# A change to a kernel

A Trainium2 kernel in Tile. Each change is traced through the code before it is run; then its result is given, and at the end why.

## The inputs

From the reference program:

~~~python
kernel_name = 'mk_flamingo_gated_d4_seqx_r8_c29ca9'
~~~

The reference program's inputs, by name, type and shape:

~~~text
x: float32 [16, 56, 256]
ctx_512: float32 [16, 1500, 64]
g_xattn: float32 [4]
g_ffn: float32 [4]
L0_xattn_Wq: float32 [256, 256]
L0_xattn_Wkv_expand: float32 [512, 64]
L0_xattn_Wout: float32 [256, 256]
L0_ffn_Wg: float32 [16, 256]
L0_ffn_W1: float32 [16, 176, 256]
L0_ffn_W2: float32 [16, 256, 176]
L0_ffn_W3: float32 [16, 176, 256]
L0_ffn_W1s: float32 [352, 256]
L0_ffn_W2s: float32 [256, 352]
L0_ffn_W3s: float32 [352, 256]
L1_xattn_Wq: float32 [2048, 256]
L1_xattn_w_kc_q: float32 [16, 128, 192]
L1_xattn_w_kc_kv: float32 [16, 128, 64]
L1_xattn_W_qr: float32 [16, 192, 64]
L1_xattn_W_kr: float32 [16, 64, 64]
L1_xattn_Wo: float32 [256, 2048]
L1_ffn_weight: float8_e4m3fn [256, 256]
L1_ffn_weight_scale: float32 []
L1_ffn_input_scale: bfloat16 []
L2_xattn_Wq: float32 [2048, 256]
L2_xattn_w_kc_q: float32 [16, 128, 192]
L2_xattn_w_kc_kv: float32 [16, 128, 64]
L2_xattn_W_qr: float32 [16, 192, 64]
L2_xattn_W_kr: float32 [16, 64, 64]
L2_xattn_Wo: float32 [256, 2048]
L2_ffn_router_w: float32 [256, 8]
L2_ffn_gate_w: float32 [8, 256, 512]
L2_ffn_up_w: float32 [8, 256, 512]
L2_ffn_down_w: float32 [8, 512, 256]
L3_xattn_Wq: float32 [2048, 256]
L3_xattn_w_kc_q: float32 [16, 128, 192]
L3_xattn_w_kc_kv: float32 [16, 128, 64]
L3_xattn_W_qr: float32 [16, 192, 64]
L3_xattn_W_kr: float32 [16, 64, 64]
L3_xattn_Wo: float32 [256, 2048]
L3_ffn_router_w: float32 [16, 256]
L3_ffn_expert_bias: float32 [16]
L3_ffn_gate_proj: float32 [16, 256, 224]
L3_ffn_up_proj: float32 [16, 256, 224]
L3_ffn_down_proj: float32 [16, 224, 256]
~~~

## The kernel

This version passes the check below. Parts that the changes do not touch are left out, as marked.

~~~python
from contextlib import ExitStack, contextmanager
import numpy as np
import concourse.bass as bass
import concourse.tile as tile
from concourse import mybir
from concourse._compat import with_exitstack
from concourse.masks import make_identity
F32 = mybir.dt.float32
BF16 = mybir.dt.bfloat16
I32 = mybir.dt.int32
U8 = mybir.dt.uint8
AF = mybir.ActivationFunctionType
ALU = mybir.AluOpType
AX = mybir.AxisListType
PSUM = bass.MemoryType.PSUM
B, S, D = 16, 56, 256
L, DC = 1500, 64
H = 16
TP = 2 * S
NT = B // 2
KP, KC = 125, 12
DQ = 192
QT = 128
# ... lines 24 to 36 left out
def flamingo_kernel(ctx: ExitStack, tc: tile.TileContext, d: dict, out: bass.AP):
# ... lines 38 to 40 left out
    const = ctx.enter_context(tc.tile_pool(name="const", bufs=1))
    wpool = ctx.enter_context(tc.tile_pool(name="wpool", bufs=2))
    stat = ctx.enter_context(tc.tile_pool(name="stat", bufs=2))
    psm = ctx.enter_context(tc.tile_pool(name="psm", bufs=2, space=PSUM))
    in_order = tc.keep_in_program_order
    def misc():
        return psm.tile([128, 512], F32, tag="m", name="m_ps")
# ... lines 48 to 56 left out
    ident = const.tile([128, 128], F32, name="ident")
# ... lines 58 to 61 left out
    xnT = const.tile([128, 2, NT, TP], F32, name="xnT")
# ... lines 63 to 66 left out
    def occupy(n, ps=None):
        ps = misc() if ps is None else ps
        for _ in range(n):
# ... lines 70 to 74 left out
    def inverse_root(pool, var, n=1):
        v = pool.tile([TP, 2, n], F32, name="v")
        half = pool.tile([TP, n], I32, name="halfbits")
        y = pool.tile([TP, n], F32, name="y")
        in_order(nc.vector.tensor_scalar(v[:, 0], var, EPS, None, ALU.add))
        in_order(nc.vector.tensor_scalar(half, v[:, 0].bitcast(I32), 1, None, ALU.logical_shift_right))
        in_order(nc.vector.tensor_scalar(y.bitcast(I32), half, -1.0, float(0x5F3759DF), ALU.mult, ALU.add))
        in_order(nc.vector.tensor_scalar(v[:, 0], v[:, 0], -0.5, None, ALU.mult))
        for i in range(3):
            if n == 1:
                in_order(nc.vector.tensor_scalar(v[:, 1], y, y, v[:, 0], ALU.mult, ALU.mult))
            else:
                in_order(nc.vector.tensor_tensor(v[:, 1], y, y, ALU.mult))
                in_order(nc.vector.tensor_tensor(v[:, 1], v[:, 1], v[:, 0], ALU.mult))
            in_order(nc.vector.scalar_tensor_tensor(y, v[:, 1], 1.5, y, ALU.add, ALU.mult))
            if i == 0:
                yield
                yield
                yield
        return y
    def inverse_root_now(pool, var, n):
        root = inverse_root(pool, var, n)
# ... lines 97 to 101 left out
    class Normed:
        def __init__(self, pool):
            self.pool, self.kept = pool, {}
        def stats(self, t):
            if t % 2 == 0:
                self.st = self.pool.tile([TP, 2, 6], F32, name="nst", bufs=4)
                self.mv = self.pool.tile([TP, 2, 2], F32, name="nmv", bufs=4)
            in_order(nc.vector.bn_stats(self.st[:, t % 2, :], x[:, t, :]))
            in_order(nc.vector.bn_aggr(self.mv[:, t % 2, :], self.st[:, t % 2, :]))
        def root(self, t):
            rstd = self.pool.tile([TP, 2], F32, name="nrstd", bufs=4)
            in_order(nc.vector.tensor_scalar(rstd, self.mv[:, :, 1], EPS, None, ALU.add))
            in_order(nc.scalar.activation(rstd, rstd, AF.Sqrt))
            self.kept[t] = self.mv, rstd
        def apply(self, t):
            mv, rstd = self.kept.pop(t)
            self.xn = self.pool.tile([TP, 2, D], F32, name="nxn")
            in_order(nc.vector.reciprocal(rstd, rstd))
            for u in range(2):
                in_order(nc.vector.tensor_scalar(
                    self.xn[:, u, :], x[:, t + u, :], mv[:, u, 0:1], rstd[:, u : u + 1], ALU.subtract, ALU.mult
                ))
        def turn(self, t, o=None):
            ps = misc()[:, 0 : 4 * TP].rearrange("p (k u c) -> p k u c", k=2, u=2)
            for u in range(2):
                for k in range(2):
                    in_order(nc.tensor.transpose(ps[:, k, u, :], self.xn[:, u, k * 128 : (k + 1) * 128], ident[0:TP, 0:TP]))
            in_order(nc.scalar.copy(xnT[:, :, t : t + 2, :] if o is None else o, ps))
    class Next:
        def __init__(self, l):
            self.l, self.whole, self.stack = l, ExitStack(), ExitStack()
            g = self.whole.enter_context(tc.tile_pool(name=f"g{l}", bufs=1, side="right", reuse_waits="tile"))
            self.G = g.tile([128, H // 2, D], F32, name="G")
            self.pool = self.stack.enter_context(tc.tile_pool(name=f"q{l}", bufs=2, side="right", reuse_waits="tile"))
            self.normed = Normed(self.pool)
            self.made = {}
        def absorb(self, *gs, idle=None):
            todo = [absorbing(self.l, g, self.G, self.pool, self.made, in_order) for g in gs]
            while todo:
                todo = [a for a in todo if next(a, self) is not self]
                if todo and idle is not None:
                    occupy(2, idle)
        def tile(self, t):
            n = self.normed
            n.stats(t)
            if t % 2 == 0 and t > 0:
                n.apply(t - 2)
                n.turn(t - 2)
            if t % 2 == 1:
                n.root(t - 1)
            if t == NT - 1:
                n.apply(t - 1)
                n.turn(t - 1)
# ... lines 155 to 169 left out
    def absorbing(l, g, G, pool, made, pin):
# ... lines 171 to 173 left out
        bufs = {1: 8, 2: 5, 3: 8}[l]
# ... lines 175 to 222 left out
        ps = misc()
        for j in range(2):
            pin(nc.tensor.matmul(ps[64 * j : 64 * j + 64, 0:D], wkv[:, j, :], wo[:, j, :], start=True, stop=True))
        pin(nc.scalar.copy(G[:, g, :], ps[:, 0:D]))
    def spread(qT, ps, g, half, engines=(0, 1, 1, 0), pin=lambda i: i):
        pv = ps.rearrange("p (t b s) -> p t b s", t=4, b=2)
        for a in range(2):
            qv = qT[:, 4 * half : 4 * half + 4, :].rearrange("p t (a s h) -> p t a h s", a=2, s=S)[:, :, a, g, :]
            for b in range(2):
                o, i = qv[64 * b : 64 * b + 64], pv[64 * a : 64 * a + 64, :, b, :]
                pin((nc.vector.tensor_copy, nc.scalar.copy)[engines[2 * a + b]](o, i))
    def queries(l, qT, G, pp, made):
        with ExitStack() as st:
            p1 = st.enter_context(tc.tile_pool(name=f"q{l}c", bufs=1, reuse_waits="tile"))
            ps_q = st.enter_context(tc.tile_pool(name=f"q{l}p", bufs=2, space=PSUM, reuse_waits="tile"))
            xT = xnT.rearrange("p k t c -> p k (t c)")
            if l == 2:
                cq = p1.tile([128, 2, S], F32, name="cq")
                sq = p1.tile([128, 2, S], F32, name="sq")
# ... lines 242 to 245 left out
            def project(g, half, M, later=False, engines=(0, 1, 1, 0)):
                pin = in_order if later else (lambda i: i)
                ps = misc()[:, 0 : 4 * TP] if later else ps_q.tile([128, 4 * TP], F32, name="q_ps")
# ... lines 249 to 251 left out
            def project_roped(g, half, M):
                rs = []
                for c in range(3):
# ... lines 255 to 264 left out
                    nc.gpsimd.tensor_tensor(r, r, o, ALU.add)
                    rs.append(r.rearrange("p n s -> p (n s)"))
# ... lines 267 to 281 left out
            for g, half in order:
                if g + 1 >= n and half == (0 if g >= n or l != 2 else 1) and g + 1 < H // 2:
                    for _ in absorbing(l, g + 1, G, pp, made, lambda i: i):
                        pass
# ... lines 286 to 296 left out
    def attention_mha(router, roping):
        with ExitStack() as st:
            ap1 = st.enter_context(tc.tile_pool(name="a0c", bufs=1))
            ap = st.enter_context(tc.tile_pool(name="a0", bufs=2))
            ps_s = st.enter_context(tc.tile_pool(name="a0s", bufs=1, space=PSUM))
            ps_t = st.enter_context(tc.tile_pool(name="a0t", bufs=2, space=PSUM))
            ps_k = st.enter_context(tc.tile_pool(name="a0k", bufs=1, space=PSUM))
# ... lines 304 to 309 left out
            k0 = ap1.tile([TP, NT, DC], F32, name="k0")
# ... lines 311 to 325 left out
            xn = ap1.tile([TP, 4, D], F32, name="xn")
# ... lines 327 to 331 left out
            in_order(nc.gpsimd.tensor_copy(identb, ident))
# ... lines 333 to 337 left out
            router.load_weights()
# ... lines 339 to 342 left out
            for _ in range(6):
                next(clear)
            for half in range(2):
                ps = turns()
                for i in range(4):
                    in_order(nc.tensor.transpose(ps[0:DC, i * TP : (i + 1) * TP], k0[:, 4 * half + i, :], ident[0:TP, 0:TP]))
                o = k0d[:, 8 * half : 8 * half + 8]
                i = bcast(ps[0:DC, 0 : 4 * TP].rearrange("p (n s) -> p n s", s=S), 2, 2)
                in_order(nc.scalar.copy(o, i))
            def keys(t):
# ... lines 353 to 355 left out
                for h in range(4):
                    i = ps[32 * h : 32 * h + 32].rearrange("p q (b s) -> p q b s", b=2)
                    in_order(nc.scalar.copy(kb[32 * h : 32 * h + 32, :, :, h, :], i))
# ... lines 359 to 369 left out
            def norm(half):
                mv = stat.tile([TP, 4, 2], F32, name="mv4")
                st = stat.tile([TP, 4, 6], F32, name="st4")
                for i in range(4):
                    in_order(nc.vector.bn_stats(st[:, i, :], x[:, 4 * half + i, :]))
                    in_order(nc.vector.bn_aggr(mv[:, i, :], st[:, i, :]))
                rstd = inverse_root_now(stat, mv[:, :, 1], 4)
                for i in range(4):
                    in_order(nc.vector.tensor_scalar(
                        xn[:, i, :], x[:, 4 * half + i, :], mv[:, i, 0:1], rstd[:, i : i + 1], ALU.subtract, ALU.mult
                    ))
            def turn_normed(half):
                for k in range(2):
                    ps = (turns, misc)[k]()
                    for i in range(4):
                        in_order(nc.tensor.transpose(ps[:, i * TP : (i + 1) * TP], xn[:, i, k * 128 : (k + 1) * 128], ident[0:TP, 0:TP]))
                    copy = nc.vector.tensor_copy if k == 0 else nc.scalar.copy
                    in_order(copy(xnT[:, k, 4 * half : 4 * half + 4, :].rearrange("p t c -> p (t c)"), ps[:, 0 : 4 * TP]))
            def queries(half):
                for q in range(4):
                    ps = (turns, misc)[q % 2]()[:, 0 : 4 * TP]
                    for k in range(2):
                        in_order(nc.tensor.matmul(
                            ps,
                            wq[:, k, q * 128 : (q + 1) * 128],
                            xnT[:, k, 4 * half : 4 * half + 4, :].rearrange("p t c -> p (t c)"),
# ... lines 396 to 399 left out
            class Pair:
                def __init__(self, t):
                    self.t = t
                def scores(self):
                    t = self.t
                    self.s = []
                    for u in range(2):
# ... lines 407 to 421 left out
                        self.s.append(s[:, 0:448].rearrange("p (h s) -> p h s", s=S))
                def shift(self):
                    self.mx = ap.tile([128, 2, 8], F32, name="mx")
                    self.p = ap.tile([128, 2, 8, S], F32, name="p0")
                    for u in range(2):
                        in_order(nc.vector.tensor_reduce(self.mx[:, u], self.s[u], AX.X, ALU.max))
                        in_order(nc.vector.tensor_tensor(self.p[:, u], self.s[u], bcast(self.mx[:, u], 2, S), ALU.subtract))
                def exps(self):
                    in_order(nc.scalar.activation(self.p, self.p, AF.Exp))
                def turned(self):
                    self.pT = ap.tile([TP, H // 2, 128], F32, name="pT0")
                    for u in range(2):
                        ps = turns()[0:TP, :].rearrange("p (g q) -> p g q", g=4)
                        for g in range(4):
                            in_order(nc.tensor.transpose(ps[:, g, :], self.p[:, u, 2 * g : 2 * g + 2, :].rearrange("p h s -> p (h s)"), ident))
                        copy = nc.scalar.copy if u == 0 else nc.vector.tensor_copy
                        in_order(copy(self.pT[:, 4 * u : 4 * u + 4, :], ps))
                def values(self):
                    self.c = misc()
# ... lines 441 to 451 left out
                def turn_context(self):
                    ps = misc()
                    for k in range(2):
                        in_order(nc.tensor.transpose(ps[:, 128 * k : 128 * k + 128], self.ctx[:, 4 * k : 4 * k + 4].rearrange("p g a c -> p (g a c)"), ident))
                    self.ctxT = ap.tile([128, 2, 2, S], F32, name="ctxT0")
                    in_order(nc.scalar.copy(self.ctxT, ps[:, 0:256].rearrange("p (k b s) -> p k b s", k=2, b=2)[:, :, :, 0:S]))
                def project(self):
                    self.o = misc()[0:TP, 0:D]
                    for k in range(2):
                        in_order(nc.tensor.matmul(self.o, self.ctxT[:, k].rearrange("p b s -> p (b s)"), wo[:, k, :], start=k == 0, stop=k == 1))
                def add(self):
                    in_order(nc.vector.scalar_tensor_tensor(
                        x[:, self.t, :], self.o, gates[0:TP, 0:1], x[:, self.t, :], ALU.mult, ALU.add
                    ))
            batches = [router.token_tiles(t, 2) for t in range(0, NT, 2)]
            def route(i, phase):
                k = i - 4 - "abc".index(phase)
                if k >= 0 and k % 2 == 0 and k // 2 < len(batches):
                    next(batches[k // 2])
            pairs = [Pair(t) for t in range(NT)]
            def at(i):
                return pairs[i] if 0 <= i < NT else None
# ... lines 474 to 480 left out
            for i in range(NT + 2):
                new, turn, last = at(i), at(i - 1), at(i - 2)
                if turn:
                    turn.turned()
                if last:
                    last.turn_context()
# ... lines 487 to 495 left out
                if turn:
                    turn.values()
                if last:
                    last.project()
                if turn:
                    turn.normalize()
                if last:
                    last.add()
# ... lines 504 to 506 left out
                if i + 1 < NT:
                    keys(i + 1)
                    pairs[i + 1].vb = make_values(i + 1)
                route(i, "c")
                route(i, "a")
                route(i, "b")
                route(i, "a")
                route(i, "b")
                if i < 4:
                    roping.rope(i)
                    roping.load(i + 2, nc.sync)
                    for _ in range(5):
                        next(clear, None)
                if i == 4:
# ... lines 521 to 527 stand in the diff
            def keys_again(t):
                kvTs[t] = kp.tile([128, L], F32, name="kvT")
                in_order(nc.sync.dma_start(kvTs[t], turned_kv[t]))
            ap1 = st.enter_context(tc.tile_pool(name=f"a{l}c", bufs=1, reuse_waits="tile"))
            qT = ap1.tile([128, NT, 8 * TP], F32, name="qT")
            G = nxt.G
            kvTs = {}
            kp = st.enter_context(tc.tile_pool(name=f"k{l}", bufs=2, reuse_waits="tile"))
            if l > 1:
                keys_again(0)
            left = queries(l, qT, G, nxt.pool, nxt.made)
            if not left:
                nxt.stack.close()
            for g in range(2 if l < 3 else 0):
                load_absorbed(l + 1, g)
            ap = st.enter_context(tc.tile_pool(name=f"a{l}", bufs=2, reuse_waits="tile"))
            dram_rd = st.enter_context(tc.tile_pool(name=f"a{l}d", bufs=3, space=bass.MemoryType.DRAM))
            ps_s = st.enter_context(tc.tile_pool(name=f"a{l}s", bufs=1, space=PSUM, reuse_waits="tile"))
# ... lines 546 to 551 left out
            nq = 8 * TP // QT
            def keys(t, z):
# ... lines 554 to 559 left out
                ps = misc()
                for c in range(4):
                    in_order(nc.tensor.transpose(
                        ps[:, c * KP : (c + 1) * KP], kv[:, t, 4 * z + c].rearrange("p b e -> p (b e)"), ident[0:KP, 0:KP]
                    ))
                in_order(nc.scalar.copy(kvTs[t][:, z * 4 * KP : (z + 1) * 4 * KP], ps[:, 0 : 4 * KP]))
                if z == 2:
                    in_order(nc.sync.dma_start(turned_kv[t], kvTs[t]))
            class Step:
                def __init__(self, t, j):
                    self.t, self.j = t, j
                def scores(self, z):
                    t, j = self.t, self.j
                    for b, o in enumerate((sp0[z], sp1[:, z, :])):
# ... lines 574 to 604 left out
                def invert(self):
# ... lines 606 to 610 left out
                    in_order(nc.gpsimd.tensor_tensor(d[:, 0:1], d[:, 0:1], d[:, 1:2], ALU.add))
                    in_order(nc.gpsimd.tensor_tensor(d[:, 2:3], d[:, 2:3], d[:, 0:1], ALU.add))
# ... lines 613 to 618 left out
                def turned(self, n):
# ... lines 620 to 622 left out
                    ps = sp0[n - 1] if 1 <= n <= 3 else misc()
                    ps = ps[0:KP, :].rearrange("p (c q) -> p c q", c=4)
                    for c in range(4):
                        k = (4 * z + c) * KP
                        in_order(nc.tensor.transpose(ps[:, c, :], self.p[b][:, k : k + KP], ident))
# ... lines 628 to 630 left out
                    else:
                        in_order(nc.scalar.copy(o, ps))
                def values(self):
                    self.pv = misc()[:, 0:QT]
# ... lines 635 to 639 left out
                def keep(self):
# ... lines 641 to 644 left out
                                cols = slice(lo - self.j * QT, hi - self.j * QT)
                                in_order(nc.vector.tensor_tensor(
                                    ctxs[self.t][64 * a : 64 * a + 64, b, lo - 448 * a : hi - 448 * a],
                                    self.pv[64 * b : 64 * b + 64, cols],
                                    self.rep[64 * b : 64 * b + 64, cols],
                                    ALU.mult,
                                ))
            def project(t):
                ctxT = ctxs.pop(t)
                ps = misc()
                for h in range(H // 2):
                    in_order(nc.tensor.matmul(ps[0:TP, 0:D], ctxT.rearrange("p b (s h) -> p h (b s)", s=S)[:, h, :], G[:, h, :], start=h == 0, stop=h == H // 2 - 1))
                yield
                in_order(nc.vector.scalar_tensor_tensor(x[:, t, :], ps[0:TP, 0:D], gates[0:TP, l : l + 1], x[:, t, :], ALU.mult, ALU.add))
# ... lines 659 to 664 stand in the diff
                return steps[i] if 0 <= i < n else None
            for z in range(3 if l == 1 else 0):
                keys(0, z)
            after = iter(())
            for k in range(n + 2):
                new, turn, val = at(k), at(k - 1), at(k - 2)
                if new:
                    if new.j == 0:
                        ctxs[new.t] = ap.tile([128, 2, H // 2 * S], F32, name="ctxT")
                    for z in range(3):
                        new.scores(z)
                        new.maxima0(z)
                    if new.t + 1 < NT and new.j in (2, 3, 4):
                        keys(new.t + 1, new.j - 2)
                next(after, None)
# ... lines 680 to 682 left out
                next(after, None)
                next(after, None)
                if val:
                    val.values()
                    val.keep()
                for i in range(6):
                    if new and i == 2:
                        new.exps1()
                        new.invert()
                    if turn:
                        turn.turned(i)
                if k == 0:
                    if left:
                        left.pop(0)(engines=(0, 0, 0, 0))
                        left.pop(0)(engines=(0, 0, 0, 0))
                    occupy(8 if l != 2 else 24)
                elif left:
                    left.pop(0)()
                    if not left:
                        nxt.stack.close()
                if behind and k >= nq:
                    next(behind, None)
                if val and val.j == nq - 1:
# ... lines 706 to 713 stand in the diff
            self.cos = pool.tile([KP, KC, DC], F32, name="cos")
            self.sin = pool.tile([KP, KC, DC], F32, name="sin")
        def load(self, t, queue, pool=None):
            if t == 0:
                in_order(queue.dma_start(self.cos, d["cos_k"]))
                in_order(queue.dma_start(self.sin, d["sin_k"]))
            self.raw[t] = (pool or self.pool).tile([KP, 2, KC, DC], F32, name="raw", bufs=2)
            in_order(queue.dma_start(self.raw[t], d["ctx"][2 * t : 2 * t + 2].rearrange("b (p c) e -> p b c e", c=KC)))
        def parts(self, t):
            hd = DC // 2
            raw = self.raw.pop(t)
            o = kv[:, t].rearrange("p c b e -> p b c e")
            in_order(nc.gpsimd.tensor_tensor(o, raw, bcast(self.cos, 1, 2), ALU.mult))
            yield
            for h in range(2):
# ... lines 729 to 731 left out
                in_order(nc.gpsimd.tensor_tensor(o[:, :, :, mine], o[:, :, :, mine], rot, ALU.add))
                yield
        def rope(self, t):
            for _ in self.parts(t):
                pass
        def rest(self, st):
            late = st.enter_context(tc.tile_pool(name="rope2", bufs=1, reuse_waits="tile"))
            for t in range(6, NT):
                self.load(t, nc.sync, late)
            for t in range(4, NT):
                yield from self.parts(t)
    class Router:
        def __init__(self, l, keep, temporary):
            self.l, self.keep, self.temporary = l, keep, temporary
            self.pool = temporary.enter_context(tc.tile_pool(name=f"r{l}", bufs=1))
            self.n_e, _, _, self.top, self.n_t, self.n_sure = MOE[l]
            self.wr = keep.tile([128, 2, self.n_e], F32, name="wr")
            self.weight = keep.tile([TP, NT, self.top], F32, name="weight")
            if l == 3:
                self.bias = keep.tile([TP, self.n_e], F32, name="bias")
# ... lines 752 to 757 left out
        def token_tile(self, t):
            l, n_e, top, pool = self.l, self.n_e, self.top, self.pool
            st = pool.tile([TP, 6], F32, name="st")
            mv = pool.tile([TP, 2], F32, name="mv")
            in_order(nc.vector.bn_stats(st, x[:, t, :]))
            in_order(nc.vector.bn_aggr(mv, st))
            rstd = yield from inverse_root(pool, mv[:, 1:2])
            xr = pool.tile([TP, top, DX], F32, name="xr")
            in_order(nc.vector.tensor_scalar(xr[:, 0, 0:D], x[:, t, :], mv[:, 0:1], rstd, ALU.subtract, ALU.mult))
# ... lines 767 to 769 left out
            for j in range(1, top):
                copy = nc.gpsimd.tensor_copy if j == 3 else nc.scalar.copy
                in_order(copy(xr[:, j, 0:D], xr[:, 0, 0:D]))
            ps = misc()
            for k in range(2):
                in_order(nc.tensor.transpose(ps[:, k * TP : (k + 1) * TP], xr[:, 0, k * 128 : (k + 1) * 128], ident[0:TP, 0:TP]))
            xt = pool.tile([128, 2, TP], F32, name="xt")
            in_order(nc.scalar.copy(xt, ps[:, 0 : 2 * TP].rearrange("p (k c) -> p k c", k=2)))
# ... lines 778 to 780 left out
            lg = misc()[0:TP, 0:n_e]
# ... lines 782 to 788 left out
            else:
                in_order(nc.vector.tensor_tensor(p, lg, self.bias, ALU.add))
# ... lines 791 to 799 left out
            if l == 2:
                in_order(nc.vector.tensor_scalar(p, p, 1.0, None, ALU.add))
# ... lines 802 to 812 left out
            in_order(nc.gpsimd.tensor_tensor(gt, gt, eq, ALU.add))
# ... lines 814 to 816 left out
            in_order(nc.vector.tensor_reduce(rank, gt, AX.X, ALU.add))
# ... lines 818 to 820 left out
            before = misc()[0:TP, 0:n_e]
# ... lines 822 to 826 left out
            if t > 0:
                in_order(nc.vector.tensor_tensor(total, sel, self.total, ALU.add))
# ... lines 829 to 832 left out
            in_order(nc.vector.tensor_tensor(place, before, small[0:TP, C_BASE : C_BASE + n_e], ALU.add))
# ... lines 834 to 837 left out
            sloti = pool.tile([TP, top], I32, name="sloti")
            in_order(nc.vector.tensor_tensor(is_j, bcast(rank, 1, top), bcast(small[0:TP, C_J : C_J + top], 2, n_e), ALU.is_equal))
            in_order(nc.vector.tensor_tensor(prod, is_j, bcast(place, 1, top), ALU.mult))
            in_order(nc.vector.tensor_reduce(slot, prod, AX.X, ALU.add))
            in_order(nc.vector.tensor_copy(sloti, slot))
            flat = rows.rearrange("a p c -> (a p) c")
            for j in range(top):
# ... lines 845 to 847 left out
                for o in self.sent:
                    tc.declare_no_dep(i.ins, o.ins, reason="different rows: a place is given once")
                self.sent.append(i)
                in_order(i)
            in_order(nc.vector.tensor_tensor(is_j, is_j, bcast(p, 1, top), ALU.mult))
            in_order(nc.vector.tensor_reduce(self.weight[:, t, :], is_j, AX.X, ALU.add))
            yield "end"
        def token_tiles(self, t, n):
# ... lines 856 to 858 left out
            st, mv = tmp("st", 6), tmp("mv", 2)
            for u in range(n):
                in_order(nc.vector.bn_stats(st[:, u, :], x[:, t + u, :]))
                in_order(nc.vector.bn_aggr(mv[:, u, :], st[:, u, :]))
            yield
            rstd = inverse_root_now(pool, mv[:, :, 1], n)
            xr = tmp("xr", top, DX, bufs=2)
            for u in range(n):
                in_order(nc.vector.tensor_scalar(
                    xr[:, u, 0, 0:D], x[:, t + u, :], mv[:, u, 0:1], rstd[:, u : u + 1], ALU.subtract, ALU.mult
                ))
            yield
            ps = misc()
            for u in range(n):
                for k in range(2):
                    c = (2 * u + k) * TP
                    in_order(nc.tensor.transpose(ps[:, c : c + TP], xr[:, u, 0, k * 128 : (k + 1) * 128], ident[0:TP, 0:TP]))
                c = C_D4 + 4 * (t + u)
                in_order(nc.gpsimd.tensor_copy(xr[:, u, :, D : D + 1], small[0:TP, c : c + top].unsqueeze(2)))
            in_order(nc.scalar.copy(xnT[:, :, t : t + n, :], ps[:, 0 : 2 * n * TP].rearrange("p (u k c) -> p k u c", u=n, k=2)))
            yield
            lg = misc()[0:TP, 0 : n * n_e].rearrange("p (u e) -> p u e", u=n)
            for u in range(n):
                for k in range(2):
                    in_order(nc.tensor.matmul(lg[:, u, :], xnT[:, k, t + u, :], self.wr[:, k, :], start=k == 0, stop=k == 1))
# ... lines 884 to 886 left out
            in_order(nc.vector.tensor_tensor(p, lg, bcast(top_p, 2, n_e), ALU.subtract))
            in_order(nc.scalar.activation(p, p, AF.Exp))
            yield
            in_order(nc.vector.tensor_reduce(sum_p, p, AX.X, ALU.add))
# ... lines 891 to 897 left out
            in_order(nc.vector.tensor_tensor(gt, gt, eq, ALU.add))
            in_order(nc.vector.tensor_reduce(rank, gt, AX.X, ALU.add))
# ... lines 900 to 902 left out
            for u in range(n):
                if so_far[u] is None:
                    in_order(nc.vector.tensor_copy(total[:, u], sel[:, u]))
                else:
                    in_order(nc.vector.tensor_tensor(total[:, u], sel[:, u], so_far[u], ALU.add))
                so_far.append(total[:, u])
            self.total = so_far[n]
            yield
            for u in range(n):
                in_order(nc.scalar.copy(xr[:, u, 1:top, 0:D], bcast(xr[:, u, 0, 0:D], 1, top - 1)))
            yield
            before = misc()[0:TP, 0 : n * n_e].rearrange("p (u e) -> p u e", u=n)
            for u in range(n):
                in_order(nc.tensor.matmul(before[:, u, :], small[0:TP, C_U : C_U + TP], sel[:, u, :], start=True, stop=so_far[u] is None))
                if so_far[u] is not None:
# ... lines 918 to 922 left out
            sloti = pool.tile([TP, 2, top], I32, name="sloti")[:, 0:n]
            in_order(nc.vector.tensor_tensor(place, before, bcast(small[0:TP, C_BASE : C_BASE + n_e], 1, n), ALU.add))
            in_order(nc.vector.tensor_tensor(prod, is_j, bcast(place, 2, top), ALU.mult))
            in_order(nc.vector.tensor_reduce(slot, prod, AX.X, ALU.add))
            in_order(nc.vector.tensor_copy(sloti, slot))
            flat = rows.rearrange("a p c -> (a p) c")
            for u in range(n):
                for j in range(top):
# ... lines 931 to 933 left out
                    for o in self.sent:
                        tc.declare_no_dep(i.ins, o.ins, reason="different rows: a place is given once")
                    self.sent.append(i)
                    in_order(i)
            in_order(nc.vector.tensor_tensor(is_j, is_j, bcast(p, 2, top), ALU.mult))
            in_order(nc.vector.tensor_reduce(self.weight[:, t : t + n, :], is_j, AX.X, ALU.add))
            yield "end"
        def table(self):
            n_e, n_t, pool, keep = self.n_e, self.n_t, self.pool, self.keep
# ... lines 943 to 945 left out
            ps = misc()
            in_order(nc.tensor.matmul(ps[0:n_c, 0:1], rep.rearrange("p e c -> p (e c)"), ones[0:TP, 0:1], start=True, stop=True))
            left = pool.tile([n_c, 2], F32, name="left")
            in_order(nc.vector.tensor_scalar(left[:, 0:1], ps[0:n_c, 0:1], small[0:n_c, C_C : C_C + 1], None, ALU.subtract))
            in_order(nc.vector.tensor_scalar(left[:, 1:2], left[:, 0:1], 0.0, None, ALU.is_gt))
            ps = misc()
            in_order(nc.tensor.matmul(ps[0:n_c, 0:1], small[0:n_c, C_U : C_U + n_c], left[:, 1:2], start=True, stop=True))
# ... lines 953 to 955 left out
            in_order(nc.vector.tensor_scalar(hot[:, 0, :], small[0:n_c, C_ROW : C_ROW + n_t], pos, left[:, 1:2], ALU.is_equal, ALU.mult))
            in_order(nc.vector.tensor_scalar(hot[:, 1, :], hot[:, 0, :], left[:, 0:1], None, ALU.mult))
            ps = misc()
            for i, c in enumerate((C_E, C_CAND)):
                in_order(nc.tensor.matmul(ps[0:1, i * 64 : i * 64 + n_t], small[0:n_c, c : c + 1], hot[:, 0, :], start=True, stop=True))
            in_order(nc.tensor.matmul(ps[0:1, 128:129], ones[0:n_c, 0:1], left[:, 1:2], start=True, stop=True))
            self.tab = keep.tile([1, 2, n_t], I32, name="tab")
            in_order(nc.vector.tensor_copy(self.tab, ps[0:1, 0:128].rearrange("p (i n) -> p i n", i=2)[:, :, 0:n_t]))
            self.live = keep.tile([1, 1], I32, name="live")
            in_order(nc.vector.tensor_copy(self.live, ps[0:1, 128:129]))
            ps = misc()
            in_order(nc.tensor.matmul(ps[:, 0:n_t], ones[0:n_c, :], hot[:, 1, :], start=True, stop=True))
            self.mask = keep.tile([128, n_t], F32, name="mask")
            in_order(nc.vector.tensor_scalar(self.mask, ps[:, 0:n_t], small[:, C_P : C_P + 1], FAR, ALU.is_le, ALU.mult))
        def finish_weights(self):
            if self.l == 3:
                red = self.pool.tile([TP, NT], F32, name="red")
                nc.vector.tensor_reduce(red, self.weight, AX.X, ALU.add)
# ... lines 974 to 982 left out
    def moe(r, nxt=None, tail=None, rest=None):
# ... lines 984 to 987 left out
        with ExitStack() as st:
            right = st.enter_context(ExitStack())
            side = {"side": "right"} if l == 0 else {}
            def pool(name, bufs, **kw):
                stack = right if "side" in kw else st
                return stack.enter_context(tc.tile_pool(name=f"f{l}{name}", bufs=bufs, reuse_waits="tile", **kw))
            pw, pp = pool("w", 4, **side), pool("", 3, **side)
            ps_h = pool("h", 2 if l == 2 else 4, space=PSUM)
            ps_o = pool("o", 2, space=PSUM)
# ... lines 997 to 1016 left out
            def turn(i, xt):
                ps = misc()
                for k in range(2):
                    in_order(nc.tensor.transpose(ps[:, k * 128 : (k + 1) * 128], xt[:, k * 128 : (k + 1) * 128], ident))
                xT = pp.tile([128, 2, 128], F32, name="xT")
                in_order(nc.scalar.copy(xT.rearrange("p k c -> p (k c)"), ps[:, 0:256]))
                to = pp.tile([128, 1], I32, name="to", bufs=5)
                in_order(nc.vector.tensor_scalar(to, xt[:, D : D + 1], r.mask[:, i : i + 1], None, ALU.add))
                return xT, to
# ... lines 1026 to 1037 left out
            def turn_hidden(h):
                ps = misc()
                for f in range(nf):
                    in_order(nc.tensor.transpose(ps[0:ft, f * 128 : (f + 1) * 128], h[:, f * ft : (f + 1) * ft], ident))
# ... lines 1042 to 1046 left out
            def down(hT, wd, to):
                ps = ps_o.tile([128, D], F32, name="y_ps")
# ... lines 1049 to 1051 left out
                in_order(nc.scalar.copy(y, ps))
# ... lines 1053 to 1057 left out
                sent.append(i)
                in_order(i)
            between = []
            if l == 0:
                sh = Shared(pool, ps_h, ps_o, side)
                now = [part for e in range(2) for part in sh.parts(e, 0)]
                between = [part for e in range(2) for part in sh.parts(e, 1)]
                before, last = tail
                next(last)
                now[0][0]()
                next(before)
                next(last)
                next(last)
                next(before)
                next(last)
                next(last)
                now[1][0]()
                next(last)
                r.table()
                next(last)
                next(last)
                next(last)
# ... lines 1080 to 1083 left out
            def tiles(lo, hi, weights, loads, during=None):
                for i in range(lo + len(loads), min(lo + 3, hi)):
                    weights.append(load_weights(i))
                    loads.append(load_rows(i))
                xs, hs, hTs = {lo: turn(lo, loads[0])}, {}, {}
                for i in range(lo, hi + 2):
                    if i + 3 < hi:
                        loads.append(load_rows(i + 3))
                        weights.append(load_weights(i + 3))
                    if i < hi:
                        hs[i] = hidden(xs[i][0], weights[i - lo][0])
                    if lo + 1 <= i <= hi:
                        hTs[i - 1] = turn_hidden(hs.pop(i - 1))
                    if i + 1 < hi:
                        xs[i + 1] = turn(i + 1, loads[i + 1 - lo])
                    if i >= lo + 2:
                        down(hTs.pop(i - 2), weights[i - 2 - lo][1], xs.pop(i - 2)[1])
                    if during:
                        during(i)
            def during(i):
                if l == 2 and i == 3:
                    load_absorbed(3, 2)
                if i % 3 == 0 and rest:
                    next(rest, None)
                if i % 4 == 3 and between:
                    for work in between.pop(0):
                        work()
                ahead = n_sure - 3 - i
                if ahead >= 0 and ahead % 2 == 0 and ahead // 2 < len(by_pe):
                    t = by_pe[len(by_pe) - 1 - ahead // 2]
                    diag[t] = pd.tile([TP, top, TP], F32, name=f"diag{t}")
                    for j in range(top):
                        in_order(nc.gpsimd.tensor_scalar(diag[t][:, j, :], ident[0:TP, 0:TP], r.weight[:, t, j : j + 1], None, ALU.mult))
            weights, loads = [], []
            if l == 0:
# ... lines 1119 to 1126 left out
                rest = rest(st)
                next(rest)
                pd = pool("d", 1)
                r.finish_weights()
            else:
# ... lines 1132 to 1134 left out
                if l == 2:
                    nxt.absorb(0)
            tiles(0, n_sure, weights, loads, during)
            for _ in rest or ():
                pass
# ... lines 1140 to 1142 left out
            if nxt:
                nxt.absorb(*((0, 1) if l == 0 else (1, 2)), idle=ps_h.tile([128, nb, 512], F32, tag="gu_ps", name="idle_ps")[:, 0, :])
            right.close()
            pt = pool("t", NT, **side)
            back = []
            for t in range(NT):
                back.append(pt.tile([TP, top, D], F32, name="back"))
# ... lines 1150 to 1152 left out
            def add_up(t):
# ... lines 1154 to 1157 left out
                else:
                    ps = ps_o.tile([TP, D], F32, tag="y_ps", name="sum_ps")
# ... lines 1160 to 1164 left out
            for t in range(NT):
                y = back[t]
                if t + 2 < NT:
                    add_up(t + 2)
                if t in by_pe:
                    in_order(nc.vector.tensor_tensor(x[:, t, :], x[:, t, :], sums.pop(t), ALU.add))
                else:
                    for j in range(top):
                        in_order(nc.vector.scalar_tensor_tensor(x[:, t, :], y[:, j, :], r.weight[:, t, j : j + 1], x[:, t, :], ALU.mult, ALU.add))
                if l == 3:
                    in_order(nc.scalar.dma_start(out_d[:, t, :], x[:, t, :]))
                if nxt:
                    nxt.tile(t)
                if l == 2 and t in (2, 4):
                    occupy(8)
    class Shared:
        def __init__(self, pool, ps_h, ps_o, side):
            self.ps_h, self.ps_o = ps_h, ps_o
# ... lines 1183 to 1185 left out
            for e in range(2):
# ... lines 1187 to 1190 left out
                self.w.append((wgu, wd))
        def parts(self, e, half):
            wgu, wd = self.w[e]
            made = {}
            def multiply(f):
                if f == 0:
                    made["hT"] = self.pp.tile([88, 2, 4 * TP], F32, name="shT")
                made[f] = []
                for s in range(2):
                    ps = self.ps_h.tile([88, 4 * TP], F32, tag="gu_ps", name="sgu_ps")
                    for k in range(2):
                        in_order(nc.tensor.matmul(
                            ps,
                            wgu[:, k, s, f * 88 : (f + 1) * 88],
                            xnT[:, k, 4 * half : 4 * half + 4, :].rearrange("p t c -> p (t c)"),
                            start=k == 0,
                            stop=k == 1,
                        ))
                    made[f].append(ps)
# ... lines 1210 to 1213 left out
            def down(v):
                ps = self.ps_o.tile([TP, D], F32, tag="y_ps", name="sy_ps")
# ... lines 1216 to 1218 left out
                in_order(nc.vector.scalar_tensor_tensor(x[:, t, :], ps, gates[0:TP, 4:5], x[:, t, :], ALU.mult, ALU.add))
# ... lines 1220 to 1222 left out
            return [[lambda f=f: multiply(f), lambda f=f: activate(f)] for f in range(2)] + [[lambda v=v: both(v)] for v in (0, 2)]
    def fp8_matrix(w8, sc):
        with tc.tile_pool(name="f1d", bufs=1, side="right", reuse_waits="tile") as p1:
            wb = p1.tile([128, 2, D], U8, name="wb")
            in_order(nc.sync.dma_start(wb, d["L1_w8"].rearrange("(k p) o -> p k o", p=128)))
            si = p1.tile([128, 1], BF16, name="si")
            in_order(nc.sync.dma_start(sc[:, 0:1], d["L1_weight_scale"].to_broadcast([128, 1])))
            in_order(nc.sync.dma_start(si, d["L1_input_scale"].to_broadcast([128, 1])))
            wi = p1.tile([128, 2, D], I32, name="wi")
            mag = p1.tile([128, 2, D], I32, name="mag")
            bits = p1.tile([128, 2, D], I32, name="bits")
            tmp = p1.tile([128, 2, D], F32, name="tmp")
            in_order(nc.vector.tensor_copy(wi, wb))
            yield
            in_order(nc.vector.tensor_scalar(mag, wi, 0x7F, None, ALU.bitwise_and))
            yield
            in_order(nc.vector.tensor_scalar(bits, mag, 960.0, None, ALU.add))
            yield
            in_order(nc.vector.tensor_scalar(bits, bits, 20, None, ALU.logical_shift_left))
            yield
            val = bits.bitcast(F32)
            in_order(nc.vector.tensor_scalar(w8, val, -(2.0**-6), None, ALU.add))
            yield
            in_order(nc.vector.tensor_scalar(tmp, mag, 8.0, None, ALU.is_lt))
            yield
            in_order(nc.vector.tensor_tensor(w8, w8, tmp, ALU.mult))
            yield
            in_order(nc.vector.tensor_tensor(w8, w8, val, ALU.add))
            yield
            in_order(nc.vector.tensor_scalar(tmp, wi, 128.0, -2.0, ALU.is_ge, ALU.mult))
            yield
            in_order(nc.vector.scalar_tensor_tensor(w8, tmp, 1.0, w8, ALU.add, ALU.mult))
            yield
            in_order(nc.vector.tensor_copy(sc[:, 1:2], si))
            yield
            in_order(nc.vector.reciprocal(sc[:, 2:3], sc[:, 1:2]))
            yield
            in_order(nc.vector.tensor_tensor(sc[:, 3:4], sc[:, 0:1], sc[:, 1:2], ALU.mult))
# ... lines 1261 to 1314 stand in the diff
            yield Router(l, keep, temporary)
    with tc.tile_pool(name="rope", bufs=1) as rope, routed(0) as r:
        roping = Roping(rope)
# ... lines 1318 to 1329 stand in the diff
        nxt = Next(3)
        moe(r, nxt)
    with routed(3) as r:
        attention_mla(3, nxt, r)
        nxt.whole.close()
        moe(r)
def _rope_tables(n, dim):
    inv = (np.float32(1.0) / np.float32(10000.0) ** (np.arange(0, dim, 2, dtype=np.float32) / np.float32(dim))).astype(np.float32)
    f = np.arange(n, dtype=np.float32)[:, None] * inv[None, :]
    sin, cos = np.repeat(np.sin(f), 2, axis=-1), np.repeat(np.cos(f), 2, axis=-1)
    half = dim // 2
    sin = np.concatenate([-sin[:, :half], sin[:, half:]], axis=-1)
    return sin.astype(np.float32), cos.astype(np.float32)
def _constants():
# ... lines 1344 to 1356 left out
    token = np.arange(NT)[None, :] * TP + p[:, None]
# ... lines 1358 to 1377 left out
def _gate_up(gate, up):
    e, _, f = gate.shape
    return np.stack([gate.reshape(e, 2, 128, f), up.reshape(e, 2, 128, f)], axis=3).transpose(0, 2, 1, 3, 4)
def _down(w, ft):
    e, f, _ = w.shape
# ... lines 1383 to 1435 left out
def kernel(**inputs):
    import concourse.bacc as bacc
    from concourse.bass_utils import run_bass_kernel_spmd
# ... lines 1439 to 1450 left out
~~~

## The check

Each version is built for the chip and then run in the instruction-level simulator with its race detector on. The run must end, and the outputs must be finite and agree with the reference within bounds. A version can fail by a data race, a semaphore race, a deadlock, NaN or inf, wrong values, a read of memory that it has not written, or a refusal by the build. The simulator fills memory that was never written with NaN and refuses most reads of bytes that still belong to an earlier tile. Tile gives a tile its slot at its first write; tiles of one tag take their slots in the order in which the code first writes them, while other ready work may be reordered; a deadlock over slots is found when the kernel is built.

## Change 1, to the kernel above

~~~diff
--- before.py
+++ after.py
@@ -521,7 +521,7 @@
                     load_absorbed(1, 0)
                     load_absorbed(1, 1)
             return batches[2:]
-    def attention_mla(l, nxt, router=None, behind=None):
+    def attention_mla(l, nxt, router=None, behind=None, tail=None):
         with ExitStack() as st:
             if router is not None:
                 router.load_weights()
@@ -659,6 +659,8 @@
                 yield
                 if router is not None:
                     yield from router.token_tile(t)
+                if tail is not None:
+                    yield from tail(t)
             steps = [Step(t, j) for t in range(NT) for j in range(nq)]
             n = len(steps)
             def at(i):
@@ -706,8 +708,13 @@
                     for _ in after:
                         pass
                     after = project(val.t)
-            for _ in after:
-                pass
+            if tail is None:
+                for _ in after:
+                    pass
+            else:
+                next(after)
+                next(after)
+            return after
     class Roping:
         def __init__(self, pool):
             self.pool, self.raw = pool, {}
@@ -1261,54 +1268,47 @@
             yield
             in_order(nc.vector.tensor_tensor(sc[:, 3:4], sc[:, 3:4], gates[:, 5:6], ALU.mult))
             yield
-    def fp8_linear(w8, sc, nxt):
-        with ExitStack() as st:
-            p1 = st.enter_context(tc.tile_pool(name="f1c", bufs=2, reuse_waits="tile"))
-            ps_o = st.enter_context(tc.tile_pool(name="f1o", bufs=4, space=PSUM, reuse_waits="tile"))
-            normed = Normed(p1)
-            products = {}
-            def quantize(t):
-                normed.apply(t)
-                v = normed.xn
-                c = p1.tile([TP, 2, D], F32, name="c8")
-                in_order(nc.vector.tensor_scalar(v, v, sc[0:TP, 2:3], None, ALU.mult))
-                in_order(nc.vector.tensor_scalar(v, v, 448.0, -448.0, ALU.min, ALU.max))
-                in_order(nc.vector.tensor_scalar(c.bitcast(I32), v.bitcast(I32), 0x7F800000, None, ALU.bitwise_and))
-                in_order(nc.vector.tensor_scalar(c, c, 2.0**-6, 1.5 * 2.0**20, ALU.max, ALU.mult))
-                in_order(nc.vector.tensor_tensor(v, v, c, ALU.add))
-                in_order(nc.vector.tensor_tensor(v, v, c, ALU.subtract))
-            def multiply(t):
-                x8 = p1.tile([128, 2, 2, TP], F32, name="x8T")
-                normed.turn(t, x8)
-                products[t] = []
-                for u in range(2):
-                    ps = ps_o.tile([TP, D], F32, name="o_ps")
-                    for k in range(2):
-                        in_order(nc.tensor.matmul(ps, x8[:, k, u, :], w8[:, k, :], start=k == 0, stop=k == 1))
-                    products[t].append(ps)
-            def add(t):
-                for u, ps in enumerate(products.pop(t)):
-                    in_order(nc.vector.scalar_tensor_tensor(x[:, t + u, :], ps, sc[0:TP, 3:4], x[:, t + u, :], ALU.mult, ALU.add))
-            for t in range(0, NT, 2):
-                normed.stats(t)
-                normed.stats(t + 1)
-                normed.root(t)
-            idle = st.enter_context(tc.tile_pool(name="f1i", bufs=1, space=PSUM, reuse_waits="tile"))
-            nxt.absorb(0, 1, idle=idle.tile([128, 512], F32, name="idle_ps"))
-            for t in range(0, NT + 4, 2):
-                if t < NT:
-                    quantize(t)
-                    multiply(t)
-                if t in (2, 4):
-                    nxt.absorb(t // 2 + 1)
-                if 2 <= t < NT + 2:
-                    add(t - 2)
-                    nxt.normed.stats(t - 2)
-                    nxt.normed.stats(t - 1)
-                    nxt.normed.root(t - 2)
-                if t >= 4:
-                    nxt.normed.apply(t - 4)
-                    nxt.normed.turn(t - 4)
+    def fp8_tile(t, w8, sc, pool):
+        def normed():
+            st = pool.tile([TP, 6], F32, name="st")
+            mv = pool.tile([TP, 2], F32, name="mv")
+            in_order(nc.vector.bn_stats(st, x[:, t, :]))
+            in_order(nc.vector.bn_aggr(mv, st))
+            rstd = yield from inverse_root(pool, mv[:, 1:2])
+            v = pool.tile([TP, D], F32, name="xn")
+            in_order(nc.vector.tensor_scalar(v, x[:, t, :], mv[:, 0:1], rstd, ALU.subtract, ALU.mult))
+            return v
+        def turn(v, o):
+            ps = misc()[:, 0 : 2 * TP].rearrange("p (k c) -> p k c", k=2)
+            for k in range(2):
+                in_order(nc.tensor.transpose(ps[:, k, :], v[:, k * 128 : (k + 1) * 128], ident[0:TP, 0:TP]))
+            in_order(nc.scalar.copy(o, ps))
+        v = yield from normed()
+        c = pool.tile([TP, D], F32, name="c8")
+        in_order(nc.vector.tensor_scalar(v, v, sc[0:TP, 2:3], None, ALU.mult))
+        in_order(nc.vector.tensor_scalar(v, v, 448.0, -448.0, ALU.min, ALU.max))
+        yield
+        yield
+        yield
+        in_order(nc.vector.tensor_scalar(c.bitcast(I32), v.bitcast(I32), 0x7F800000, None, ALU.bitwise_and))
+        in_order(nc.vector.tensor_scalar(c, c, 2.0**-6, 1.5 * 2.0**20, ALU.max, ALU.mult))
+        in_order(nc.vector.tensor_tensor(v, v, c, ALU.add))
+        in_order(nc.vector.tensor_tensor(v, v, c, ALU.subtract))
+        yield
+        x8 = pool.tile([128, 2, TP], F32, name="x8T")
+        turn(v, x8)
+        yield
+        yield
+        yield
+        ps = misc()[0:TP, 0:D]
+        for k in range(2):
+            in_order(nc.tensor.matmul(ps, x8[:, k, :], w8[:, k, :], start=k == 0, stop=k == 1))
+        yield
+        in_order(nc.vector.scalar_tensor_tensor(x[:, t, :], ps, sc[0:TP, 3:4], x[:, t, :], ALU.mult, ALU.add))
+        yield
+        v = yield from normed()
+        yield "last"
+        turn(v, xnT[:, :, t, :])
     @contextmanager
     def routed(l):
         with tc.tile_pool(name=f"r{l}c", bufs=1) as keep, ExitStack() as temporary:
@@ -1318,12 +1318,20 @@
         tail = attention_mha(r, roping)
         nxt = Next(1)
         moe(r, nxt, tail, roping.rest)
-    with tc.tile_pool(name="f1w", bufs=1, reuse_waits="tile") as keep:
-        matrix = keep.tile([128, 2, D], F32, name="w8"), keep.tile([128, 4], F32, name="sc")
-        attention_mla(1, nxt, behind=fp8_matrix(*matrix))
+    with ExitStack() as keep:
+        f1w = keep.enter_context(tc.tile_pool(name="f1w", bufs=1, reuse_waits="tile"))
+        matrix = f1w.tile([128, 2, D], F32, name="w8"), f1w.tile([128, 4], F32, name="sc")
+        parts8 = keep.enter_context(tc.tile_pool(name="f1c", bufs=1, reuse_waits="tile"))
+        left = attention_mla(1, nxt, behind=fp8_matrix(*matrix), tail=lambda t: fp8_tile(t, *matrix, parts8))
         nxt.whole.close()
         nxt = Next(2)
-        fp8_linear(*matrix, nxt)
+        with tc.tile_pool(name="f1i", bufs=1, space=PSUM, reuse_waits="tile") as idle:
+            nxt.absorb(0, 1, idle=idle.tile([128, 512], F32, name="idle_ps"))
+            for i in range(12):
+                next(left)
+            nxt.absorb(2)
+            for _ in left:
+                pass
     with routed(2) as r:
         attention_mla(2, nxt, r)
         nxt.whole.close()
~~~

### Trace

1. Diff by hunk.
 - `attention_mla` gains `tail`.
 - `project(t)` continues into `tail(t)` after its add to `x`.
 - After the loop, with a tail, only two `next(after)` run, and `after` is returned.
 - `fp8_linear` goes. `fp8_tile` arrives with pool tiles `st`, `mv`, `v`, `half`, `y`, `xn`, `c8`, `x8T` in `f1c` (bufs=1), and PSUM through `misc()` (tag "m", 2 slots). It reads `sc[:,2:3]`, `sc[:,3:4]` and `w8`, and writes `x` and `xnT`.
 - The driver opens `f1w` and `f1c`, runs attention with both `behind=fp8_matrix` and the tail, then opens `f1i` (one bank), calls `nxt.absorb`, and advances `left` 12 times and to its end.

2. Loop sizes. TP = 112 and QT = 128, so `nq = 8 * TP // QT` = 7. `steps` has n = 56 entries and k runs 0..57. `val` is step k-2, so `val.j == nq - 1` first holds at k = 8. There `after = project(0)` is made and nothing of it has run yet. At k = 15, `for _ in after: pass` drains it completely before `project(1)` is made. At k = 57, `project(6)` is drained and `project(7)` made.

3. Yields of one `project` with the tail:
 - matmuls, 1;
 - add, statistics and the three yields of `inverse_root`, 3;
 - scale and clamp, 3;
 - rounding, 1;
 - turn, 3;
 - product, 1;
 - add to `x`, 1;
 - second `inverse_root`, 3;
 - "last", 1.
 That is 17 yields, so the 18th `next` writes `xnT`. The printed loop gives three nexts per k (lines 680 to 682 are left out), so project(0) would reach `xnT` at k = 14, and at k = 15 at the latest.

4. Does the tail overwrite `xnT` while layer 1's own queries still read it? `left.pop(0)` runs twice at k = 0 and once per later k. Steps with t = 0 need every g of half 0 in `qT` at once, so only the second half, at most 8 projections, can be deferred. Those are emitted by k = 6. The earliest tail write of `xnT` comes later in program order, and Tile tracks the write after read. The question closes on `elif left: left.pop(0)()`.

5. The tail of tile 7 outside `attention_mla`. The first `next(after)` emits the matmuls that read `ctxT` and `G`. The second emits the add, statistics and the first part of the root, and stops at the first of three yields. Neither `ap` nor `G` is touched after that, so closing `st` and `nxt.whole` leaves nothing behind. The remaining nexts:
 - 1 and 2 are root yields;
 - 3 finishes `v` and the clamp;
 - 4 and 5 are empty;
 - 6 rounds;
 - 7 turns;
 - 8 and 9 are empty;
 - 10 multiplies;
 - 11 adds to `x`;
 - 12 stops in the second root.
 Five positions remain before exhaustion (two root yields, "last", then the end), counted again: two root yields, "last", end is four. No StopIteration arises, and `for _ in left` writes `xnT[:, :, 7, :]`.

6. Who writes `sc` and `w8` before `fp8_tile` reads them? The old `fp8_linear` ran after `attention_mla` had returned, so program order put all of `fp8_matrix` first. Now both generators interleave. The pace of the writer is `if behind and k >= nq: next(behind, None)`, one advance per k from k = 7, placed after the nexts of `after` within the same k.

7. Advances of `fp8_matrix`:
 - first: the DMAs (including `sc[:, 0:1]`) and `wi`;
 - 2: `mag`;
 - 3 and 4: `bits`;
 - 5: the first write of `w8`;
 - 6: `tmp`;
 - 7 and 8: `w8`;
 - 9: `tmp`;
 - 10: the final `w8`;
 - 11: `sc[:, 1:2]`;
 - 12: `reciprocal(sc[:, 2:3], ...)`;
 - 13 and 14: `sc[:, 3:4]`.
 Advance m falls at k = 6 + m. So `w8` is complete at k = 16, `sc[:, 2:3]` is written at k = 18, and `sc[:, 3:4]` is first written at k = 19.

8. Readers for tile 0. At k = 9, nexts 1 to 3 run; at k = 10, nexts 4 to 6. Next 5 emits `nc.vector.tensor_scalar(v, v, sc[0:TP, 2:3], None, ALU.mult)`. At that point `behind` has been advanced at k = 7, 8, 9, three times. The read is emitted eight steps before the write. Next 12, at k = 12, multiplies by `w8` after five advances, when only `val - 2**-6` is in it. Next 13, at k = 13, reads `sc[:, 3:4]`, also unwritten.

9. Could left-out lines 680 to 682 change this? Extra nexts of `after` there would only make the read earlier. Even fewer nexts would not help: the drain at k = 15 forces all of project(0) out, with eight advances of `behind` before that point in k = 7..14 and a ninth at k = 15. Twelve are needed. No printed line advances `behind` elsewhere.

10. Could scheduling repair it? Dependencies come from the access history in program order. A read emitted before the write becomes a write-after-read edge, so the reciprocal waits for the read. Both are also pinned by `in_order` on VectorE. No schedule puts the value there first.

11. What do the bytes hold? The `sc` tile already has its slot at k = 10, because the DMA into `sc[:, 0:1]` is its first write. `sc[:, 2:3]` itself has no writer as part of this tile. `f1w` opens at the same level as the closed `rope` pool, whose `cos` takes 12*64*4 = 3072 bytes per partition. `w8` takes 2048 and `sc` 16 more, so `sc` plausibly lies over old `cos` bytes. Either these bytes still belong to an earlier tile, which the simulator refuses, or they are fresh NaN. Both are an unwritten read.

12. Remaining places. `ps` of the fp8 product is held over one yield, and `misc()` has two slots; slots come from the free pool, and left-out lines hide part of the traffic, so this stays open. `f1i` adds one bank after attention's PSUM pools have closed. `x[:, t, :]` is updated by tracked VectorE operations. `tensor_scalar` with a [112,1] fp32 pointer scalar from SBUF is legal.

13. Weighing. The read of `sc[0:TP, 2:3]` for tile 0 precedes its only writer on every schedule. It is met before the half-built `w8` could show as wrong values, and a PSUM slot cycle is only a possibility. The forecast is a failure by a read of memory not yet written; NaN in the results is the nearest alternative name.

Verdict before the run: it reads memory that it has not written, or goes out of bounds (chance of passing: 4 in 100).

### Result

The version read memory that it had not written, or went out of bounds.

~~~text
RuntimeError: Attempt to read data for sbuf tensor sc_3517 (id: 609) accessed memory that's potentially conflicting with
  - cos_98 (line 721, id: 17)
~~~

## Trying a fix

Steps 7, 8 and 11 already found it: sc_3517 (id 609) is read where cos_98 (line 721, id 17) lay. Repair: finish fp8_matrix before project(0) exists. Separately, group 3 loses its absorb, on which the omitted n in queries likely relies.

~~~diff
--- before.py
+++ after.py
@@ -704,5 +704,6 @@
                         nxt.stack.close()
                 if behind and k >= nq:
-                    next(behind, None)
+                    for _ in range(8):
+                        next(behind, None)
                 if val and val.j == nq - 1:
                     for _ in after:
@@ -1331,4 +1332,5 @@
                 next(left)
             nxt.absorb(2)
+            nxt.absorb(3)
             for _ in left:
                 pass
~~~

Eight advances at k = 7 and eight at k = 8 exhaust the 14 yields of fp8_matrix before project(0) is made, so w8 and sc precede every read whatever lines 680 to 682 hold. f1d opens no earlier and closes sooner. Group 3 is absorbed again, as in the passing version. The build already accepted the slots. What remains is the tail's numerics and a fault in left-out lines, so a pass is likely. Chance of passing: 83 in 100.

The patched version passed the check.

The run confirms the cure (the patched version was not run on a chip): `fp8_matrix` ends at k = 8, before `project(0)` exists. The patch gives up the spread of its fourteen parts over k = 7 to 20, packing them into two steps. The tail stays. `nxt.absorb(3)` guessed at left-out lines: neither its need nor a fault at group 3 is proven.

## Why change 1 failed

Dependencies follow the order of emission in the code, and the check refuses most reads of bytes that the tile has not written. Outside a run-time loop, and where the dependency is kept, a write emitted after the read can only wait for it, never feed it. Before the change one advance per k was enough: `fp8_matrix` ended at k = 21, and `fp8_linear` was called after `attention_mla` had returned.

A chip would be harmed, by the code: tile 0 would use leftover scales and a half-built `w8`. Tile 1 (sixth next at k = 17, fourteenth at k = 20) would also precede `sc[:, 2:3]` and the final `sc[:, 3:4]`. Not run.

The trace in hindsight. The forecast was right. Steps 7 and 8 decided it. The counts of step 7 hold, and so does step 8's finding that the read of `sc[:, 2:3]` comes at k = 10, after three advances of `behind`.

Step 3 is false in its count: it misses the `yield` between the add in `project` and the tail, which the diff prints. There are 18 yields, and the 19th `next` writes `xnT`, at k = 15 by the printed nexts.

Step 8's next numbers are therefore one too low. Next 6 reads `sc[:, 2:3]`, still at k = 10. Next 13 multiplies by `w8`, at k = 13 after six advances, with the same half-built value in it. Next 14, also at k = 13, reads `sc[:, 3:4]`.

Step 5 is false in the same way. The second `next(after)` emits only the add and stops before the statistics. Of the twelve nexts in the driver, 1 to 3 stop at the three root yields, 4 clamps, 7 rounds, 8 turns, 11 multiplies and 12 adds to `x`. Its first number, five, is right (three root yields, "last", end), and its recount of four is wrong. Its conclusions, that `ap` and `G` are not touched later and that no StopIteration arises, hold.

Step 4's "at most 8 projections" rests on left-out lines of `queries`. Step 8's exact k values rest on the printed nexts, but step 9 bounds them correctly with the drain at k = 15.

The result settles step 11's alternative: the bytes belonged to `cos`. Step 12's doubt over the `misc()` slots is settled for the check, since the patched version keeps `fp8_tile` unchanged and builds without a deadlock.

To carry over. When a consumer is moved into a loop where a generator builds its operands piece by piece, count the advances of both generators and compare the place of each operand's last write with the place of its first read, column by column: first the trip, then the order within the trip.
